# A change to a kernel

A Trainium2 kernel in raw Bass for eight cores. Each change is traced through the code before it is run; then its result is given, and at the end why.

## The inputs

From the reference program:

~~~python
kernel_name = 'mk_seq_postln_d1_jaxref_2048_dfad7b'
def setup_inputs(seed: int = 0):
    np.random.seed(seed)
    _w = jnp.asarray
    def _L0_attn_setup():
        import jax, jax.numpy as jnp
        import numpy as np
        NUM_HEADS = 16
        NUM_KV_HEADS = 4
        HEAD_DIM = 128
        ROPE_THETA = 10000.0
        def rope_cos_sin(seq_len):
            inv_freq = 1.0 / ROPE_THETA ** (jnp.arange(0, HEAD_DIM, 2, dtype=jnp.float32) / HEAD_DIM)
            t = jnp.arange(seq_len, dtype=jnp.float32)
            freqs = jnp.outer(t, inv_freq)
            return (jnp.cos(freqs), jnp.sin(freqs))
        def apply_rope(x, cos, sin):
            B, H, S, D = x.shape
            xr = x.reshape(B, H, S, D // 2, 2)
            x_real, x_imag = (xr[..., 0], xr[..., 1])
            c = cos[None, None, :, :]
            s = sin[None, None, :, :]
            rot_real = x_real * c - x_imag * s
            rot_imag = x_real * s + x_imag * c
            return jnp.stack([rot_real, rot_imag], axis=-1).reshape(B, H, S, D)
        key = jax.random.key(seed)
        ks = jax.random.split(key, 5)
        H = 2048
        kvd = NUM_KV_HEADS * HEAD_DIM
        sc = 1.0 / np.sqrt(H)
        return {'hidden_states': jax.random.normal(ks[0], (2, 2048, H), dtype=jnp.float32), 'Wq': jax.random.normal(ks[1], (H, H), dtype=jnp.float32) * sc, 'Wk': jax.random.normal(ks[2], (H, kvd), dtype=jnp.float32) * sc, 'Wv': jax.random.normal(ks[3], (H, kvd), dtype=jnp.float32) * sc, 'Wo': jax.random.normal(ks[4], (H, H), dtype=jnp.float32) * sc}
    _L0_attn_in = _L0_attn_setup()
    def _L0_ffn_setup():
        import jax, jax.numpy as jnp
        import numpy as np
        B, S, D = (4, 2048, 2048)
        E, F, K = (8, 1024, 2)
        SF = 1024
        EPS = 1e-06
        def _rmsnorm(x, w, eps=EPS):
            var = jnp.mean(x * x, axis=-1, keepdims=True)
            return x * jax.lax.rsqrt(var + eps) * w
        key = jax.random.key(seed)
        ks = jax.random.split(key, 9)
        g = lambda k, shape, scale: jax.random.normal(k, shape, jnp.float32) * scale
        return {'x': g(ks[0], (B, S, D), 1.0), 'rms_weight': jnp.ones((D,), jnp.float32), 'router_w': g(ks[1], (D, E), 0.02), 'w_gate': g(ks[2], (E, D, F), 0.02), 'w_up': g(ks[3], (E, D, F), 0.02), 'w_down': g(ks[4], (E, F, D), 0.02), 'sw_gate': g(ks[5], (D, SF), 0.02), 'sw_up': g(ks[6], (D, SF), 0.02), 'sw_down': g(ks[7], (SF, D), 0.02)}
    _L0_ffn_in = _L0_ffn_setup()
    _d = {
        "L0_attn_hidden_states": _L0_attn_in["hidden_states"],
        "L0_attn_Wq": _L0_attn_in["Wq"],
        "L0_attn_Wk": _L0_attn_in["Wk"],
        "L0_attn_Wv": _L0_attn_in["Wv"],
        "L0_attn_Wo": _L0_attn_in["Wo"],
        "L0_ffn_rms_weight": _L0_ffn_in["rms_weight"],
        "L0_ffn_router_w": _L0_ffn_in["router_w"],
        "L0_ffn_w_gate": _L0_ffn_in["w_gate"],
        "L0_ffn_w_up": _L0_ffn_in["w_up"],
        "L0_ffn_w_down": _L0_ffn_in["w_down"],
        "L0_ffn_sw_gate": _L0_ffn_in["sw_gate"],
        "L0_ffn_sw_up": _L0_ffn_in["sw_up"],
        "L0_ffn_sw_down": _L0_ffn_in["sw_down"],
    }
    _x0 = _d["L0_attn_hidden_states"]
    _d["L0_attn_hidden_states"] = jax.random.normal(jax.random.fold_in(jax.random.key(seed), 1), (2, 8192, 2048), dtype=_x0.dtype)
    del _x0
    return _d
~~~

## The kernel

This version passes the check below. Parts that the changes do not touch are left out, as marked.

~~~python
import numpy as np
import ml_dtypes
import concourse.bass as bass
import concourse.mybir as mybir
from concourse.bass_utils import run_bass_kernel_spmd
from contextlib import ExitStack
F32 = mybir.dt.float32
BF16 = mybir.dt.bfloat16
U32 = mybir.dt.uint32
AF = mybir.ActivationFunctionType
ALU = mybir.AluOpType
AX = mybir.AxisListType
S, D, HD, NH, NKV = 8192, 2048, 128, 16, 4
KVD = NKV * HD
TME = 2048
NCH = S // 128
NMY = TME // 128
# ... lines 18 to 25 stand in the diff
SBUF_TOP = 229312
SBUF_BYTES = SBUF_TOP
def build_nc():
    nc = bass.Bass("TRN2", target_bir_lowering=False)
    din = {}
    def dI(name, shape, dt=F32):
        din[name] = nc.dram_tensor(name, list(shape), dt, kind="ExternalInput").ap()
        return din[name]
    xT = dI("xT", (16, 128, 8192))
    xmine = dI("xmine", (TME, D))
    wq = dI("wq", (4, 128, 8192))
    wk = dI("wk", (128, 8192)); wv = dI("wv", (128, 8192))
    rope = dI("rope", (16, 128, 1024))
    wo = dI("wo", (NH, 128, D))
    rw = dI("rw", (D,))
# ... lines 41 to 47 stand in the diff
    r_sp = nc.dram_tensor("r_sp", [16, 2048], F32, kind="Internal").ap()
    at_sp = nc.dram_tensor("at_sp", [NH, 128, TME], BF16, kind="Internal").ap()
# ... lines 50 to 57 stand in the diff
        o = (galloc_off[0] + align - 1) // align * align
        galloc_off[0] = o + nb
        return nc.alloc_sbuf_tensor_at(name, list(shape), dt, offset=o)
    cexpb = galloc("cexpb", (128, 1), F32)
    R0 = (galloc_off[0] + 63) // 64 * 64
    p8 = nc.alloc_psum_tensor("p8", [128, 4096], F32)
    bank = [p8[:, i * 512:(i + 1) * 512] for i in range(8)]
    names = ("init ld_wk ld_wv ld_wq0 ld_wq1 ld_wq2 ld_wq3 ld_x0 ld_x1 ld_x2 ld_x3 "
             "ld_tab0 ld_tab1 kq kqfree rm v vfree rope st_q0 st_q1 "
             "ld_qb0 ld_qb1 ld_qb2 sel s ex av avc add strip accm zc1 st_z ld_z zred zrec st_r ld_r nrm "
             "st_a0 st_a1 st_a2 st_a3 "
             "ld_c zt st_zt ld_rt ld_s0 ld_s1 ld_s2 ld_s3 ld_s4 ld_s5 ld_s6 ld_s7 ld_wo pc ld_xr0 ld_xr1 ld_xr2 ld_at0 ld_at1 ld_rwb wo x1p ln sq sq2 x1n h st_x1_0 st_x1_1 st_x1_2 "
# ... lines 70 to 76 stand in the diff
    S_ = {n: stack.enter_context(nc.semaphore(n)) for n in names}
    def at_off(name, shape, dt, off):
        assert off % 64 == 0 and off + {F32: 4, U32: 4, BF16: 2}[dt] * int(np.prod(shape[1:])) <= SBUF_TOP, name
        return nc.alloc_sbuf_tensor_at(name, list(shape), dt, offset=off)
    kt_own = at_off("kt_own", (128, 4 * 2048), BF16, R0)
    v_own = at_off("v_own", (128, 16 * 512), BF16, R0 + 16384)
    BIG = R0 + 32768
# ... lines 84 to 86 left out
    R3 = BIG + 98304
# ... lines 88 to 96 left out
    NB = 8
    qb = [at_off(f"qb{i}", (128, 4 * 512), BF16, R3 + 4096 * i) for i in range(3)]
    o2 = R3 + 12288
# ... lines 100 to 124 left out
    h_t = [at_off(f"h{i}", (128, 2048), BF16, BIG + 36864 + 4096 * i) for i in range(3)]
    rw_b = at_off("rw_b", (128, 2048), F32, BIG + 86016)
    hT = at_off("hT", (128, 2 * 16384), BF16, R3)
    a_sh = at_off("a_sh", (128, NFC * 2048), BF16, R0)
    ring = [at_off(f"ring{i}", (128, 4096), BF16, BIG + 8192 * i) for i in range(12)]
# ... lines 130 to 137 stand in the diff
        o = (small[0] + 63) // 64 * 64
        small[0] = o + {F32: 4, U32: 4, BF16: 2}[dt] * int(np.prod(shape[1:]))
# ... lines 140 to 146 stand in the diff
    l_bn = [tail(f"l_bn{i}", (128, 24), F32) for i in range(2)]
    s_u = [tail(f"s_u{i}", (128, NMY), U32) for i in range(2)]
    widx = tail("widx", (128, NBL * 12), U32)
    r_w1 = tail("r_w1", (128, NMY), F32)
    r_w2 = tail("r_w2", (128, NMY), F32)
# ... lines 152 to 169 stand in the diff
        KQ0.append(KQ0[-1] + (4 if kind == "kv" else 16))
    def x_slot(t):
        return xsl[t] if t < 4 else xsl[t % 2]
# ... lines 173 to 186 left out
    def pe_p1(e):
        nv = 0
        for s, (kind, t) in enumerate(STEPS):
            x = x_slot(t)
            x_loaded(e, t)
            if kind == "kv":
                if s == 0:
                    e.wait_ge(S_["ld_wk"], 16)
                for h in range(4):
                    n = KQ0[s] + h
                    e.wait_ge(S_["kqfree"], max(0, n - 3))
                    for j in range(NJ):
                        ins = e.matmul(bank[n % 4], wk_sb[:, j * 512 + h * 128:j * 512 + (h + 1) * 128],
                                       x[:, j * 512:(j + 1) * 512], start=(j == 0), stop=(j == NJ - 1))
                    ins.then_inc(S_["kq"], 1)
                if s == 0:
                    e.wait_ge(S_["ld_wv"], 16)
                for c in range(4):
                    e.wait_ge(S_["vfree"], max(0, nv - 3))
                    for j in range(NJ):
                        ins = e.matmul(bank[4 + nv % 4], x[:, j * 512 + c * 128:j * 512 + (c + 1) * 128],
                                       wv_sb[:, j * 512:(j + 1) * 512], start=(j == 0), stop=(j == NJ - 1))
                    ins.then_inc(S_["v"], 1)
                    nv += 1
            else:
                for h in range(NH):
# ... lines 213 to 216 left out
                    for j in range(NJ):
                        o = (h // 4) * 8192 + j * 512 + (h % 4) * 128
                        ins = e.matmul(bank[n % 4], wq_sb[:, o:o + 128],
                                       x[:, j * 512:(j + 1) * 512], start=(j == 0), stop=(j == NJ - 1))
                    ins.then_inc(S_["kq"], 1)
    def pe_av(e, n):
        u, i = n // NG, n % NG
        g, eb = u // 16, expS[n % NB]
# ... lines 225 to 227 left out
        for k, kc in enumerate(chunks(i)):
            ins = e.matmul(bank[6], v_of(g, kc), eb[:, k * 512:(k + 1) * 512],
                           start=(kc == 0), stop=(kc == 63))
        ins.then_inc(S_["av"], 1)
    def pe_strips(e, n):
# ... lines 233 to 238 left out
        for m in range(lo, i + 1):
            k = 2 if m < 21 else 0
            st = m - lo
            ins = e.matmul(bank[7][32 * st:32 * st + 32, :], e_bf[:, 32 * (u % 4):32 * (u % 4) + 32],
# ... lines 243 to 245 left out
        ins.then_inc(S_["strip"], 1)
    def pe_acc(e, u):
        e.wait_ge(S_["add"], 21 * (u + 1))
        for k in range(2):
            ins = e.matmul(bank[7][32 * k:32 * k + 32, :], e_f[:, 32 * (u % 4):32 * (u % 4) + 32],
                           acc[u % 2][:, k * 512:(k + 1) * 512], start=False, stop=(u % 4 == 3),
                           tile_position=(0, 32 * k))
        ins.then_inc(S_["accm"], 1)
    def pe_p2(e):
        e.wait_ge(S_["sel"], 4)
        for n in range(NG * UNITS + 2):
            u, i = n // NG, n % NG
            if n < NG * UNITS:
# ... lines 259 to 262 left out
                for k, kc in enumerate(chunks(i)):
                    ins = e.matmul(bank[3 * (n % 2) + k], kt_of(g, kc),
                                   qb[b % 3][:, hh * 512:(hh + 1) * 512],
                                   start=True, stop=True)
                ins.then_inc(S_["s"], 1)
# ... lines 268 to 273 left out
    def pe_wo(e, t, half):
# ... lines 275 to 281 left out
        for n in range(2):
            o = 1024 * half + 512 * n
            for h in range(NH):
                ins = e.matmul(bank[2 * half + n],
                               at_b[p % 2][:, h * 256 + (t % 2) * 128:h * 256 + (t % 2) * 128 + 128],
                               wo_h[h][:, o:o + 512], start=(h == 0), stop=(h == NH - 1))
        ins.then_inc(S_["wo"], 1)
    def pe_tr(e, t):
        e.wait_ge(S_["h"], t + 1)
        for half in range(2):
            e.wait_ge(S_["hT"], max(0, 2 * (t - 1) + half + 1))
            for j in range(8):
                ins = e.transpose(bank[4 + half][:, j * 64:(j + 1) * 64].bitcast(BF16),
                                  h_t[t % 3][:, half * 1024 + j * 128:half * 1024 + (j + 1) * 128],
                                  c_id[:])
            ins.then_inc(S_["tr"], 1)
    def pe_logits(e, t):
        e.wait_ge(S_["hT"], 2 * t + 2)
        o = (t // 8) * 16384 + (t % 8) * 128
        for j in range(NJ):
            ins = e.matmul(bank[7][:, t * 8:(t + 1) * 8], hT[:, o + j * 1024:o + j * 1024 + 128],
                           rtw_b[:, j * 8:(j + 1) * 8], start=(j == 0), stop=(j == NJ - 1))
        ins.then_inc(S_["lg"], 1)
# ... lines 305 to 316 left out
    def pe_gu_shared(e, half, fc):
        n = 8 * half + fc
        if half == 0:
            e.wait_ge(S_[f"ld_s{fc}"], 16)
        w = ring[fc]
        for m in range(2):
            e.wait_ge(S_["sil" if m == 0 else "act"], max(0, 2 * n if m == 0 else n))
            for j in range(NJ):
                for q in range(2):
                    o = half * 16384 + j * 1024 + q * 512
                    ins = e.matmul(bank[2 * m + q], w[:, m * 2048 + j * 128:m * 2048 + (j + 1) * 128],
                                   hT[:, o:o + 512], start=(j == 0), stop=(j == NJ - 1))
            ins.then_inc(S_["gu"], 1)
    def pe_places(e):
        e.wait_ge(S_["mask"], 1)
        e.matmul(bank[6][:, 0:128], c_tri[:], r_m[:], start=True, stop=True)
        e.matmul(bank[6][:, 128:256], c_one[:], r_m[:], start=True, stop=True).then_inc(S_["plc"], 1)
    def pe_p4(e):
        for half in range(2):
            for fc in range(NFC):
                pe_gu_shared(e, half, fc)
                if half == 0 and fc == 0:
                    pe_places(e)
# ... lines 340 to 380 stand in the diff
    def pe_p6(e):
        for t in range(NMY):
            for n in range(4):
                w = piece(e, QF + n)
                if t >= 2:
                    e.wait_ge(S_["sum1"], 2 * (t - 2) + n // 2 + 1)
# ... lines 387 to 394 stand in the diff
                ins.then_inc(S_["sd"], 1)
    def tensor_prog(e):
# ... lines 397 to 402 left out
    def act_p1(e):
        nv = 0
        for kind, t in STEPS:
            for c in range(4 if kind == "kv" else 0):
# ... lines 407 to 409 left out
                e.copy(v[:].rearrange("p (h x) -> p h x", h=4)[:, :, kc * 128:(kc + 1) * 128],
                       bank[4 + nv % 4].rearrange("p (h x) -> p h x", h=4)).then_inc(S_["vfree"], 1)
                nv += 1
    def act_p2(e):
        for n in range(NG * UNITS):
            w = 512 * len(chunks(n % NG))
            e.wait_ge(S_["s"], n + 1)
            if n >= NB:
                e.wait_ge(S_["strip"], strips_done(n - NB))
                m = n - NB
                e.wait_ge(S_["add"], 21 * (m // NG) + min(m % NG + 1, 21))
            p = 1536 * (n % 2)
            e.activation(expS[n % NB][:, 0:w], p8[:, p:p + w], AF.Exp, bias=-SHIFT,
                         scale=float(HD ** -0.5)).then_inc(S_["ex"], 1)
# ... lines 424 to 445 left out
    def act_p4(e):
        e.wait_ge(S_["rt"], 2)
        e.activation(r_p[:], r_p[:], AF.Exp).then_inc(S_["rexp"], 1)
        for n in range(16):
            for q in range(2):
# ... lines 451 to 470 stand in the diff
            e.activation(l_s[t % 2][:, 0:1], l_s[t % 2][:, 6:7], AF.Sqrt).then_inc(S_["sq2"], 1)
            e.wait_ge(S_["ln2"], LNS2 * (t + 1))
# ... lines 473 to 482 left out
    def dve_p1(e):
        nq = 0
        for s, (kind, t) in enumerate(STEPS):
            cs, sn = tab[s % 2][:, 0:512], tab[s % 2][:, 512:1024]
            e.wait_ge(S_[f"ld_tab{s % 2}"], 16 * (s // 2 + 1))
            for h in range(4 if kind == "kv" else NH):
# ... lines 489 to 492 left out
                e.tensor_tensor(rm1[:], b, cs, ALU.mult).then_inc(S_["rm"], 1)
                e.tensor_tensor(rm2[0:64, :], b[64:128, :], sn[64:128, :], ALU.mult
                                ).then_inc(S_["rm"], 1)
                e.tensor_tensor(rm2[64:128, :], b[0:64, :], sn[0:64, :], ALU.mult).then_inc(S_["kqfree"], 1)
                if kind == "kv":
                    dst = (kt_own[:, h * 2048 + t * 512:h * 2048 + (t + 1) * 512] if t < 4 else
                           kt_rest[:, h * 6144 + (t - 4) * 512:h * 6144 + (t - 3) * 512])
                else:
                    dst = qst[nq % 2][:]
# ... lines 502 to 505 left out
                e.tensor_tensor(dst, rm1[:], rm2[:], ALU.add).then_inc(S_["rope"], 1)
    def dve_zsum(e, b):
        e.wait_ge(S_["accm"], 4 * (b + 1))
        e.wait_ge(S_["st_z"], 16 * b)
        e.tensor_copy(zs[:], bank[7]).then_inc(S_["zc1"], 1)
# ... lines 511 to 530 left out
    def dve_p2(e):
# ... lines 532 to 538 left out
        for u in range(UNITS):
            for i in range(21):
# ... lines 541 to 544 left out
                if i == 0:
                    e.wait_ge(S_["accm"], max(0, u - 1))
                    e.tensor_copy(acc[u % 2][:], expS[n % NB][:, 0:1024]).then_inc(S_["add"], 1)
                else:
                    e.wait_ge(S_["add"], 21 * u + i)
                    e.tensor_tensor(acc[u % 2][:], acc[u % 2][:], expS[n % NB][:, 0:1024], ALU.add
                                    ).then_inc(S_["add"], 1)
# ... lines 552 to 554 left out
            e.tensor_copy(avr[u % 4][:], bank[6]).then_inc(S_["avc"], 1)
        for i in (3, 9, 15):
            dve_tail(e, 15, i)
    def dve_x1(e, t):
# ... lines 559 to 561 left out
        for half in range(2):
            xs = x[:, half * 1024:(half + 1) * 1024]
            e.wait_ge(S_["wo"], 2 * t + half + 1)
            e.tensor_tensor(xs, xs, p8[:, half * 1024:(half + 1) * 1024], ALU.add).then_inc(S_["x1p"], 1)
# ... lines 566 to 573 left out
        e.tensor_scalar(s[:, 6:7], s[:, 5:6], 1e-5, None, ALU.add).then_inc(S_["ln"], 1)
# ... lines 575 to 577 left out
        e.tensor_scalar(s[:, 7:8], s[:, 5:6], s[:, 1:2], 1e-6, ALU.mult, ALU.add).then_inc(S_["ln"], 1)
# ... lines 579 to 581 left out
        e.tensor_scalar(s[:, 3:4], s[:, 4:5], s[:, 0:1], -1.0, ALU.mult, ALU.mult).then_inc(S_["ln"], 1)
    def dve_h(e, t):
# ... lines 584 to 588 left out
        e.scalar_tensor_tensor(h_t[t % 3][:], xr[t % 3][:], l_s[t % 2][:, 1:2], rw_b[:],
                               ALU.mult, ALU.mult).then_inc(S_["h"], 1)
# ... lines 591 to 596 left out
    def t8(ap):
        return ap.rearrange("p (t x) -> p t x", x=8)
    def over8(ap):
        return ap.unsqueeze(2).broadcast_to([128, NMY, 8])
    def overt(ap):
        return ap.unsqueeze(1).broadcast_to([128, NMY, 8])
    def dve_route(e):
# ... lines 604 to 606 left out
        e.tensor_reduce(r_v1[:], t8(lg), AX.X, ALU.max).then_inc(rt, 1)
        e.wait_ge(rt, 1)
        e.tensor_tensor(t8(r_p[:]), t8(lg), over8(r_v1[:]), ALU.subtract).then_inc(rt, 1)
        e.wait_ge(S_["rexp"], 1)
        e.tensor_reduce(r_v2[:], t8(r_p[:]), AX.X, ALU.add).then_inc(rt, 1)
# ... lines 612 to 614 left out
        e.tensor_tensor(t8(r_p[:]), t8(r_p[:]), over8(r_v2[:]), ALU.mult).then_inc(rt, 1)
        e.wait_ge(rt, 5)
        e.tensor_reduce(r_v1[:], t8(r_p[:]), AX.X, ALU.max).then_inc(rt, 1)
        e.wait_ge(rt, 6)
        e.tensor_tensor(t8(r_c[:]), t8(r_p[:]), over8(r_v1[:]), ALU.is_equal).then_inc(rt, 1)
        e.wait_ge(rt, 7)
        e.tensor_tensor(t8(r_c[:]), t8(r_c[:]), overt(c_f[:, 0:8]), ALU.mult).then_inc(rt, 1)
        e.wait_ge(rt, 8)
        e.tensor_reduce(r_x[:], t8(r_c[:]), AX.X, ALU.max).then_inc(rt, 1)
        e.wait_ge(rt, 9)
        e.tensor_tensor(t8(r_o1[:]), t8(r_c[:]), over8(r_x[:]), ALU.is_equal).then_inc(rt, 1)
        e.wait_ge(rt, 10)
        e.scalar_tensor_tensor(r_p[:], r_o1[:], -2.0, r_p[:], ALU.mult, ALU.add).then_inc(rt, 1)
        e.wait_ge(rt, 11)
        e.tensor_reduce(r_v2[:], t8(r_p[:]), AX.X, ALU.max).then_inc(rt, 1)
        e.wait_ge(rt, 12)
        e.tensor_tensor(t8(r_c[:]), t8(r_p[:]), over8(r_v2[:]), ALU.is_equal).then_inc(rt, 1)
        e.wait_ge(rt, 13)
        e.tensor_tensor(t8(r_c[:]), t8(r_c[:]), overt(c_f[:, 0:8]), ALU.mult).then_inc(rt, 1)
        e.wait_ge(rt, 14)
        e.tensor_reduce(r_x[:], t8(r_c[:]), AX.X, ALU.max).then_inc(rt, 1)
        e.wait_ge(rt, 15)
        e.tensor_tensor(t8(r_o2[:]), t8(r_c[:]), over8(r_x[:]), ALU.is_equal).then_inc(rt, 1)
        e.wait_ge(rt, 16)
        e.tensor_tensor(r_m[:], r_o1[:], r_o2[:], ALU.add).then_inc(S_["mask"], 1)
        e.tensor_tensor(r_x[:], r_v1[:], r_v2[:], ALU.add).then_inc(rt, 1)
# ... lines 641 to 643 left out
        e.tensor_tensor(r_w1[:], r_v1[:], r_x[:], ALU.mult).then_inc(rt, 1)
        e.tensor_tensor(r_w2[:], r_v2[:], r_x[:], ALU.mult).then_inc(rt, 1)
    def dve_places(e):
        pt = S_["pt"]
        pre, tot = bank[6][:, 0:128], bank[6][:, 128:256]
        e.memset(r_exc[:, 0:8], 0.0).then_inc(pt, 1)
        e.wait_ge(S_["plc"], 1)
        for t in range(NMY):
            e.wait_ge(pt, t + 1)
# ... lines 653 to 678 stand in the diff
            e.wait_ge(pt, P + 3 * k + 1)
            e.tensor_reduce(sf[:], t8(r_c[:]), AX.X, ALU.add).then_inc(pt, 1)
# ... lines 681 to 695 stand in the diff
                        ).then_inc(S_["widx"], 1)
    def dve_p4(e):
# ... lines 698 to 700 left out
        for n in range(16):
            half, fc = n // 8, n % 8
            e.wait_ge(S_["gu"], 2 * n + 2)
            e.wait_ge(S_["sil"], 2 * n + 2)
            o = fc * 2048 + half * 1024
            e.tensor_tensor(a_sh[:, o:o + 1024], sil[n % 2][:], p8[:, 1024:2048], ALU.mult
                            ).then_inc(S_["act"], 1)
            if n == 0:
# ... lines 709 to 727 stand in the diff
            L = LNS2 * t
            e.wait_ge(S_[f"ld_xo{t % 4}"], 16 * (t // 4 + 1))
            for half in range(2):
# ... lines 731 to 733 left out
                e.tensor_tensor(xs, xs, p8[:, o:o + 1024], ALU.add).then_inc(S_["sum1"], 1)
            for k in range(2):
# ... lines 736 to 738 left out
                e.scalar_tensor_tensor(x[:], yg[2 * (t % 4) + k][:], (r_w1, r_w2)[k][:, t:t + 1], x[:],
                                       ALU.mult, ALU.add).then_inc(S_["sum2"], 1)
# ... lines 741 to 747 left out
            e.tensor_scalar(s[:, 6:7], s[:, 5:6], 1e-5, None, ALU.add).then_inc(S_["ln2"], 1)
# ... lines 749 to 763 left out
        for s, (kind, t) in enumerate(STEPS):
# ... lines 765 to 780 left out
                    in_=q_sp[4 * g:4 * g + 4, :, qt * 512:(qt + 1) * 512].rearrange("h p q -> p h q")
                    ).then_inc(S_[f"ld_qb{b % 3}"], 16)
# ... lines 783 to 791 stand in the diff
            g, qt = b // 4, b % 4
            if 1 <= b <= 13:
# ... lines 794 to 807 left out
            e.dma_start(out=rb[:], in_=r_sp[b].partition_broadcast(128)).then_inc(S_["ld_r"], 16)
            for hh in range(4):
# ... lines 810 to 815 stand in the diff
                sp_at_load(e, 0)
    def sp_xr(e, t):
# ... lines 818 to 834 left out
    def sp_p3(e):
# ... lines 836 to 838 left out
        for t in range(2, NMY):
            sp_xr(e, t)
# ... lines 841 to 854 stand in the diff
        for fc in range(NFC):
            if fc == 4:
# ... lines 857 to 859 left out
            e.dma_start(out=ring[fc][:], in_=we_sp[(96 + fc) * 128:(97 + fc) * 128, :]
                        ).then_inc(S_[f"ld_s{fc}"], 16)
# ... lines 862 to 866 left out
    def sp_p5(e):
        sp_hs(e, 0)
        sp_hs(e, 1)
# ... lines 870 to 879 stand in the diff
        else:
            e.wait_ge(S_[f"st_o{t % 4}"], 16 * (t // 4))
# ... lines 882 to 907 left out
    def pool_w(e, dst, src, name):
        e.dma_start(out=dst.rearrange("p (a n) -> p a n", n=2048),
                    in_=src.rearrange("p (a n) -> p a n", n=2048)).then_inc(S_[name], 16)
# ... lines 911 to 919 left out
            pool_x(e, t)
    def pool_p2(e):
# ... lines 922 to 927 stand in the diff
        for h in range(NH):
            e.dma_start(out=wo_h[h][:], in_=wo[h]).then_inc(S_["ld_wo"], 16)
    def pool_p3(e):
        for t in range(NMY):
# ... lines 932 to 934 left out
            e.wait_ge(S_["h"], t + 1)
            e.dma_start(out=h_sp[t * 128:(t + 1) * 128, :], in_=h_t[t % 3][:]
# ... lines 937 to 943 stand in the diff
                e.indirect_dma_start(out=hs_sp, out_offset=bass.IndirectOffsetOnAxis(
                    ap=s_u[k][:, t:t + 1], axis=0), in_=hrow[t % 8][:], in_offset=None
                    ).then_inc(S_[f"sc{t // 8}"], 16)
    def pool_free(e, q):
# ... lines 948 to 950 left out
        elif q < 20:
            e.wait_ge(S_["gu"], 16 + 2 * (q - 12) + 2)
        else:
            b, i = (q - 20) // 12, (q - 20) % 12
# ... lines 955 to 961 stand in the diff
            e.indirect_dma_start(out=ring[q % 12][:], out_offset=None, in_=we_sp,
                                 in_offset=bass.IndirectOffsetOnAxis(ap=widx[:, q - 8:q - 7], axis=0)
                                 ).then_inc(S_[f"ld_p{q % 12}"], 16)
    def pool_p6(e):
        for n in range(4):
# ... lines 967 to 974 stand in the diff
            for k in range(2):
                e.indirect_dma_start(out=yg[2 * (t % 4) + k][:], out_offset=None, in_=y_sp,
                                     in_offset=bass.IndirectOffsetOnAxis(ap=s_u[k][:, t:t + 1], axis=0)
# ... lines 978 to 993 left out
def kernel(L0_attn_hidden_states, L0_attn_Wq, L0_attn_Wk, L0_attn_Wv, L0_attn_Wo,
# ... lines 995 to 997 left out
        return np.asarray(a, dtype=np.float32)
# ... lines 999 to 1012 left out
        return np.concatenate([f32(experts), f32(shared)[None]], axis=0)
# ... lines 1014 to 1016 left out
    gu = np.concatenate([cols(with_shared(L0_ffn_w_gate, L0_ffn_sw_gate), 128),
                         cols(with_shared(L0_ffn_w_up, L0_ffn_sw_up), 128)], axis=3)
    dn = cols(with_shared(L0_ffn_w_down, L0_ffn_sw_down), 512)
# ... lines 1020 to 1023 left out
    tables = np.concatenate([np.concatenate([cb, cb], 0).reshape(128, 16, 512),
                             np.concatenate([sb, -sb], 0).reshape(128, 16, 512)], axis=2)
    tables = tables.transpose(1, 0, 2).astype(np.float32)
    cst_b = np.concatenate([np.eye(128), np.triu(np.ones((128, 128)), 1), np.ones((128, 128))],
# ... lines 1028 to 1034 stand in the diff
    nc = build_nc()
    in_maps = []
    for c in range(8):
# ... lines 1038 to 1054 left out
~~~

## The check

Each version is built for the chip and then run in the instruction-level simulator with its race detector on. The run must end, and the outputs must be finite and agree with the reference within bounds. A version can fail by a data race, a semaphore race, a deadlock, NaN or inf, wrong values, a read of memory that it has not written, or a refusal by the build. The simulator fills memory that was never written with NaN and refuses most reads of bytes that still belong to an earlier tile. The race detector takes semaphore waits and drains, with what follows from them, as order. Queue order serves between TensorE's matmuls and transposes, except in the row-tile case below; on another engine it does not order a compute instruction's write after an earlier compute instruction's read, whatever the distance. It also counts as data races, when nothing orders them, two engines on one PSUM bank and 32-partition quadrant, reads included; two matmuls from different row tiles of one tiling mode into one bank and quadrant; and two Pool instructions in which different Q7 cores both read or both write the same 16 partitions, the cores being counted from each operand's start partition. A wait on an engine's compute instruction covers its earlier compute instructions. Most reads of SBUF or PSUM bytes last written under another tensor's name are refused, padding included.

## Change 1, to the kernel above

~~~diff
--- before.py
+++ after.py
@@ -18,8 +18,12 @@
 NJ = D // 128
 E, F = 8, 1024
 NFC = F // 128
-BT = 512
-NBL = 15
+BLK = [((512 * (i // 2), 512) if i % 2 == 0 else (4096 + 256 * (i // 2), 256)) for i in range(15)]
+NBL = len(BLK)
+NROW = 8 * 512 + 7 * 256
+K0 = [0]
+for _, ntok in BLK:
+    K0.append(K0[-1] + ntok // 32)
 SHIFT = 12.0
 THETA = 10000.0
 SBUF_BASE = 16576
@@ -41,7 +45,7 @@
     rtw = dI("rtw", (128, NJ * E))
     we = dI("we", (108, 128, 4096))
     cst_b = dI("cst_b", (128, 384), BF16)
-    cst_f = dI("cst_f", (128, 35))
+    cst_f = dI("cst_f", (128, 43))
     dout = nc.dram_tensor("out", [TME, D], F32, kind="ExternalOutput").ap()
     q_sp = nc.dram_tensor("q_sp", [NH, 128, TME], BF16, kind="Internal").ap()
     z_sp = nc.dram_tensor("z_sp", [16, 128, 512], F32, kind="Internal").ap()
@@ -50,8 +54,8 @@
     we_sp = nc.dram_tensor("we_sp", [108 * 128, 4096], BF16, kind="Internal").ap()
     x1_sp = nc.dram_tensor("x1_sp", [TME, D], F32, kind="Internal").ap()
     h_sp = nc.dram_tensor("h_sp", [TME, D], BF16, kind="Internal").ap()
-    hs_sp = nc.dram_tensor("hs_sp", [NBL * BT, D], BF16, kind="Internal").ap()
-    y_sp = nc.dram_tensor("y_sp", [NBL * BT, D], BF16, kind="Internal").ap()
+    hs_sp = nc.dram_tensor("hs_sp", [NROW, D], BF16, kind="Internal").ap()
+    y_sp = nc.dram_tensor("y_sp", [NROW, D], BF16, kind="Internal").ap()
     galloc_off = [SBUF_BASE]
     def galloc(name, shape, dt, align=64):
         nb = {F32: 4, BF16: 2}[dt] * int(np.prod(shape[1:]))
@@ -70,7 +74,7 @@
              "st_h0 st_h1 st_h2 tr hT lg rt rexp mask plc pt widx "
              "ld_hr0 ld_hr1 ld_hr2 ld_hr3 ld_hr4 ld_hr5 ld_hr6 ld_hr7 sc0 sc1 "
              "ld_p0 ld_p1 ld_p2 ld_p3 ld_p4 ld_p5 ld_p6 ld_p7 ld_p8 ld_p9 ld_p10 ld_p11 "
-             "gu sil act ld_hs0 ld_hs1 dn evA evD st_y0 st_y1 st_y2 st_y3 "
+             "gu sil act ld_hs0 ld_hs1 hst hse dn evA evD st_y0 st_y1 st_y2 st_y3 st_y4 st_y5 st_y6 st_y7 "
              "ld_xo0 ld_xo1 ld_xo2 ld_xo3 sd sum1 sum2 ld_yg0 ld_yg1 ld_yg2 ld_yg3 ld_yg4 ld_yg5 ld_yg6 "
              "ld_yg7 ln2 out st_o0 st_o1 st_o2 st_o3 bar").split()
     stack = ExitStack()
@@ -130,8 +134,9 @@
     hrow = [at_off(f"hrow{i}", (128, 2048), BF16, BIG + 65536 + 4096 * i) for i in range(8)]
     yg = [at_off(f"yg{i}", (128, 2048), BF16, BIG + 4096 * i) for i in range(8)]
     hs_t = [at_off(f"hs{i}", (128, 8192), BF16, R3 + 16384 * i) for i in range(2)]
-    a_t = [at_off(f"a{i}", (128, NFC * 512), BF16, R3 + 32768 + 8192 * i) for i in range(2)]
-    y_t = [at_off(f"y{i}", (128, 2048), BF16, R3 + 49152 + 4096 * i) for i in range(4)]
+    hs_r = at_off("hs_r", (128, 8192), BF16, R3 + 32768)
+    a_t = at_off("a", (128, NFC * 512), BF16, R3 + 49152)
+    y_t = [at_off(f"y{i}", (128, 512), BF16, R3 + 57344 + 1024 * i) for i in range(8)]
     xo = [at_off(f"xo{i}", (128, 2048), F32, R3 + 8192 * i) for i in range(4)]
     small = [o2 + 2048 + 384 + 8192 + 768]
     def tail(name, shape, dt):
@@ -140,7 +145,7 @@
         return at_off(name, shape, dt, o)
     c_b = tail("c_b", (128, 384), BF16)
     c_id, c_tri, c_one = c_b[:, 0:128], c_b[:, 128:256], c_b[:, 256:384]
-    c_f = tail("c_f", (128, 35), F32)
+    c_f = tail("c_f", (128, 43), F32)
     rtw_b = tail("rtw_b", (128, NJ * E), BF16)
     zt = tail("zt", (128, D), BF16)
     l_s = [tail(f"l_s{i}", (128, 8), F32) for i in range(2)]
@@ -152,18 +157,22 @@
     r_v1 = tail("r_v1", (128, NMY), F32)
     r_v2 = tail("r_v2", (128, NMY), F32)
     r_x = tail("r_x", (128, NMY), F32)
-    r_u = tail("r_u", (128, E), F32)
-    r_end = tail("r_end", (128, E), F32)
+    r_n = {k: tail(f"r_{k}", (128, E), F32) for k in ("a", "odd", "pend", "oend", "slot", "row", "A", "T", "C", "f")}
+    r_x1 = tail("r_x1", (128, 2), F32)
     r_eb = tail("r_eb", (128, NBL), F32)
     r_exc = tail("r_exc", (128, 17 * E), F32)
     r_m = tail("r_m", (128, 128), BF16)
     r_o1 = tail("r_o1", (128, 128), F32)
     r_o2 = tail("r_o2", (128, 128), F32)
     r_p = tail("r_p", (128, 128), F32)
+    assert small[0] <= SBUF_TOP - 2048
+    sil1 = at_off("sil1", (128, 1024), BF16, SBUF_TOP - 2048)
     small[0] = R3 + 65536
     r_c = tail("r_c", (128, 128), F32)
-    sil = [tail(f"sil{i}", (128, 1024), BF16) for i in range(2)] if o2 + 10240 + 384 + 768 - R3 - 65536 > 4700 else [
-        tail("sil0", (128, 1024), BF16), at_off("sil1", (128, 1024), BF16, SBUF_TOP - 2048)]
+    r_e1 = tail("r_e1", (128, E * NBL), F32)
+    r_e2 = r_c[:, 0:E * NBL]
+    sil = [tail("sil0", (128, 1024), BF16), sil1]
+    assert small[0] <= o2 + 2048 + 384 + 8192 + 768
     STEPS = [("kv", t) for t in range(4)] + [("q", t) for t in range(4)] + [("kv", t) for t in range(4, 16)]
     KQ0 = [0]
     for kind, t in STEPS:
@@ -340,41 +349,65 @@
     def piece(e, q):
         e.wait_ge(S_[f"ld_p{q % 12}"], 16 * ((q - 8) // 12 + 1))
         return ring[q % 12]
+    def pe_hs(e, b, fc):
+        nt = BLK[b][1]
+        src = hs_t[1] if b == 0 else hs_r
+        g = 8 * b + fc
+        e.wait_ge(S_[f"ld_hs{b % 2}"], 16 * (b // 2 + 1))
+        if fc >= 4 or b <= 1:
+            e.wait_ge(S_["hse"], max(0, g - 3))
+        if fc < 4 and b >= 2:
+            e.wait_ge(S_["evA"], K0[b - 1] // 2)
+            e.wait_ge(S_["evD"], K0[b - 1] // 2)
+        ps = bank[4 + fc % 4].bitcast(BF16)
+        for jj in range(2):
+            for tt in range(nt // 128):
+                o = tt * 2048 + (2 * fc + jj) * 128
+                ins = e.transpose(ps[:, jj * nt + tt * 128:jj * nt + (tt + 1) * 128], src[:, o:o + 128], c_id)
+        ins.then_inc(S_["hst"], 1)
     def pe_block_gu(e, b):
-        e.wait_ge(S_[f"ld_hs{b % 2}"], 16 * (b // 2 + 1))
+        nt = BLK[b][1]
         for fc in range(NFC):
             n = 8 * b + fc
             w = piece(e, 8 + 12 * b + fc)
+            if fc == 0:
+                e.wait_ge(S_["hse"], 8 * (b + 1))
             for m in range(2):
                 if m == 0:
                     e.wait_ge(S_["sil"], SIL0 + max(0, n - 1))
                 else:
                     e.wait_ge(S_["act"], ACT0 + max(0, n - 1))
                 for j in range(NJ):
-                    ins = e.matmul(bank[2 * m + n % 2],
+                    ins = e.matmul(bank[2 * m + n % 2][:, 0:nt],
                                    w[:, m * 2048 + j * 128:m * 2048 + (j + 1) * 128],
-                                   hs_t[b % 2][:, j * 512:(j + 1) * 512],
+                                   hs_t[b % 2][:, j * nt:(j + 1) * nt],
                                    start=(j == 0), stop=(j == NJ - 1))
                 ins.then_inc(S_["gu"], 1)
+            if b + 1 < NBL:
+                pe_hs(e, b + 1, fc)
     def pe_block_down(e, b):
+        nt = BLK[b][1]
+        if b + 1 < NBL:
+            e.wait_ge(S_["hse"], 8 * (b + 2))
         for n in range(4):
             w = piece(e, 8 + 12 * b + 8 + n)
             parts = (range(0, 7), range(7, 8)) if n == 0 else (range(8),)
             for part in parts:
-                for tt in range(4):
-                    k = 16 * b + 4 * n + tt
+                for tt in range(nt // 128):
+                    k = K0[b] + (nt // 128) * n + tt
                     if part[0] == 0:
                         e.wait_ge(S_["act"], ACT0 + 8 * b + 7)
                         e.wait_ge(S_["evA" if k % 2 == 0 else "evD"], max(0, k // 2 - 1))
                     else:
                         e.wait_ge(S_["act"], ACT0 + 8 * (b + 1))
                     for fc in part:
-                        ins = e.matmul(bank[4 + tt],
-                                       a_t[b % 2][:, fc * 512 + tt * 128:fc * 512 + (tt + 1) * 128],
+                        ins = e.matmul(bank[4 + k % 4], a_t[:, fc * 512 + tt * 128:fc * 512 + (tt + 1) * 128],
                                        w[:, fc * 512:(fc + 1) * 512], start=(fc == 0), stop=(fc == 7))
                     if part[-1] == 7:
                         ins.then_inc(S_["dn"], 1)
     def pe_p5(e):
+        for fc in range(NFC):
+            pe_hs(e, 0, fc)
         for b in range(NBL):
             pe_block_gu(e, b)
             pe_block_down(e, b)
@@ -387,8 +420,8 @@
                 elif t == 0:
                     e.wait_ge(S_["act"], ACT0 + 8 * NBL)
                 else:
-                    e.wait_ge(S_["evA"], 8 * NBL)
-                    e.wait_ge(S_["evD"], 8 * NBL)
+                    e.wait_ge(S_["evA"], K0[NBL] // 2)
+                    e.wait_ge(S_["evD"], K0[NBL] // 2)
                 for fc in range(NFC):
                     ins = e.matmul(bank[4 * (t % 2) + n], a_sh[:, fc * 2048 + t * 128:fc * 2048 + (t + 1) * 128],
                                    w[:, fc * 512:(fc + 1) * 512], start=(fc == 0), stop=(fc == 7))
@@ -451,20 +484,29 @@
                 e.wait_ge(S_["gu"], 2 * n + 1)
                 e.wait_ge(S_["act"], max(0, n - 1))
                 e.activation(sil[n % 2][:, q * 512:(q + 1) * 512], bank[q], AF.Silu).then_inc(S_["sil"], 1)
+    def act_hs(e, b, fc):
+        nt = BLK[b][1]
+        e.wait_ge(S_["hst"], 8 * b + fc + 1)
+        if fc == 0:
+            e.wait_ge(S_["gu"], 16 if b == 0 else 32 + 16 * max(0, b - 1))
+        e.copy(hs_t[b % 2][:, 2 * fc * nt:(2 * fc + 2) * nt], bank[4 + fc % 4].bitcast(BF16)[:, 0:2 * nt]
+               ).then_inc(S_["hse"], 1)
     def act_p5(e):
+        for fc in range(NFC):
+            act_hs(e, 0, fc)
         for b in range(NBL):
+            nt = BLK[b][1]
             for fc in range(NFC):
                 n = 8 * b + fc
                 e.wait_ge(S_["gu"], 32 + 2 * n + 1)
                 e.wait_ge(S_["act"], ACT0 + max(0, n - 1))
-                e.activation(sil[n % 2][:, 0:512], bank[n % 2], AF.Silu).then_inc(S_["sil"], 1)
-            for k in range(16):
-                if k % 2 == 0:
-                    n, tt = k // 4, k % 4
-                    e.wait_ge(S_["dn"], 16 * b + k + 1)
-                    if n == 0:
-                        e.wait_ge(S_[f"st_y{tt}"], 16 * b)
-                    e.copy(y_t[tt][:, n * 512:(n + 1) * 512], bank[4 + tt]).then_inc(S_["evA"], 1)
+                e.activation(sil[n % 2][:, 0:nt], bank[n % 2][:, 0:nt], AF.Silu).then_inc(S_["sil"], 1)
+                if b + 1 < NBL:
+                    act_hs(e, b + 1, fc)
+            for k in range(K0[b], K0[b + 1], 2):
+                e.wait_ge(S_["dn"], k + 1)
+                e.wait_ge(S_[f"st_y{k % 8}"], 16 * (k // 8))
+                e.copy(y_t[k % 8][:], bank[4 + k % 4]).then_inc(S_["evA"], 1)
     def act_p6(e):
         for t in range(NMY):
             e.wait_ge(S_["ln2"], LNS2 * t + 6)
@@ -653,26 +695,61 @@
             e.tensor_tensor(r_exc[:, 8 * t + 8:8 * t + 16], r_exc[:, 8 * t:8 * t + 8],
                             tot[:, 8 * t:8 * t + 8], ALU.add).then_inc(pt, 1)
         n_e = r_exc[:, 128:136]
+        N = r_n
         e.wait_ge(pt, 17)
-        e.tensor_scalar(r_u[:], n_e, 0.0, None, ALU.is_gt).then_inc(pt, 1)
-        for k in range(1, TME // BT):
-            e.wait_ge(pt, 17 + k)
-            e.scalar_tensor_tensor(r_u[:], n_e, float(BT * k), r_u[:], ALU.is_gt, ALU.add).then_inc(pt, 1)
-        P = 17 + TME // BT
+        e.tensor_scalar(N["odd"][:], n_e, 0.0, None, ALU.is_gt).then_inc(pt, 1)
+        e.tensor_scalar(N["a"][:], n_e, 256.0, None, ALU.is_gt).then_inc(pt, 1)
+        for i, k in enumerate((3, 5, 7)):
+            e.wait_ge(pt, 19 + i)
+            e.scalar_tensor_tensor(N["a"][:], n_e, 256.0 * k, N["a"][:], ALU.is_gt, ALU.add).then_inc(pt, 1)
+        for i, k in enumerate((2, 4, 6)):
+            e.wait_ge(pt, 22 + i)
+            e.scalar_tensor_tensor(N["odd"][:], n_e, 256.0 * k, N["odd"][:], ALU.is_gt, ALU.add
+                                   ).then_inc(pt, 1)
+        e.wait_ge(pt, 25)
+        e.tensor_tensor(N["odd"][:], N["odd"][:], N["a"][:], ALU.subtract).then_inc(pt, 1)
+        e.wait_ge(pt, 26)
+        e.tensor_copy(N["pend"][:], N["a"][:]).then_inc(pt, 1)
+        e.tensor_copy(N["oend"][:], N["odd"][:]).then_inc(pt, 1)
+        for x in range(1, 8):
+            e.wait_ge(pt, 26 + 2 * x)
+            e.tensor_tensor(N["pend"][:, x:x + 1], N["pend"][:, x - 1:x], N["a"][:, x:x + 1], ALU.add
+                            ).then_inc(pt, 1)
+            e.tensor_tensor(N["oend"][:, x:x + 1], N["oend"][:, x - 1:x], N["odd"][:, x:x + 1], ALU.add
+                            ).then_inc(pt, 1)
+        P = 42
         e.wait_ge(pt, P)
-        e.tensor_copy(r_end[:], r_u[:]).then_inc(pt, 1)
-        for x in range(1, 8):
-            e.wait_ge(pt, P + x)
-            e.tensor_tensor(r_end[:, x:x + 1], r_end[:, x - 1:x], r_u[:, x:x + 1], ALU.add).then_inc(pt, 1)
-        P += 8
-        e.wait_ge(pt, P)
-        e.tensor_tensor(r_u[:], r_end[:], r_u[:], ALU.subtract).then_inc(pt, 1)
-        e.wait_ge(pt, P + 1)
-        e.tensor_scalar(r_u[:], r_u[:], float(BT), None, ALU.mult).then_inc(pt, 1)
+        e.tensor_scalar(r_x1[:, 0:1], N["pend"][:, 7:8], -8.0, 0.0, ALU.add, ALU.max).then_inc(pt, 1)
+        e.tensor_scalar(r_x1[:, 1:2], N["pend"][:, 7:8], 512.0, -7680.0, ALU.mult, ALU.add).then_inc(pt, 1)
+        e.tensor_tensor(N["A"][:], N["pend"][:], N["a"][:], ALU.subtract).then_inc(pt, 1)
+        e.tensor_tensor(N["slot"][:], N["oend"][:], N["odd"][:], ALU.subtract).then_inc(pt, 1)
+        e.tensor_scalar(N["T"][:], N["a"][:], 512.0, None, ALU.mult).then_inc(pt, 1)
+        e.wait_ge(pt, P + 5)
+        e.tensor_scalar(N["A"][:], N["A"][:], 512.0, None, ALU.mult).then_inc(pt, 1)
+        e.tensor_scalar(r_x1[:, 0:1], r_x1[:, 0:1], 2.0, None, ALU.mult).then_inc(pt, 1)
+        e.wait_ge(pt, P + 7)
+        e.tensor_scalar(N["slot"][:], N["slot"][:], r_x1[:, 0:1], None, ALU.add).then_inc(pt, 1)
+        e.wait_ge(pt, P + 8)
+        e.tensor_scalar(N["f"][:], N["slot"][:], 7.0, None, ALU.is_ge).then_inc(pt, 1)
+        e.tensor_scalar(N["row"][:], N["slot"][:], 256.0, 4096.0, ALU.mult, ALU.add).then_inc(pt, 1)
+        e.tensor_scalar(N["C"][:], N["slot"][:], 256.0, r_x1[:, 1:2], ALU.mult, ALU.add).then_inc(pt, 1)
+        e.wait_ge(pt, P + 11)
+        e.tensor_tensor(N["C"][:], N["C"][:], N["f"][:], ALU.mult).then_inc(pt, 1)
+        e.wait_ge(pt, P + 12)
+        e.tensor_tensor(N["row"][:], N["row"][:], N["C"][:], ALU.add).then_inc(pt, 1)
+        e.wait_ge(pt, P + 13)
+        e.tensor_tensor(N["C"][:], N["row"][:], N["T"][:], ALU.subtract).then_inc(pt, 1)
+        e.wait_ge(pt, P + 14)
+        e.tensor_tensor(N["C"][:], N["C"][:], N["A"][:], ALU.subtract).then_inc(pt, 1)
         e.tensor_tensor(r_p[:], r_exc[:, 0:128], pre, ALU.add).then_inc(pt, 1)
-        e.wait_ge(pt, P + 3)
-        e.tensor_tensor(t8(r_p[:]), t8(r_p[:]), overt(r_u[:]), ALU.add).then_inc(pt, 1)
-        P += 4
+        e.wait_ge(pt, P + 16)
+        e.tensor_tensor(t8(r_c[:]), t8(r_p[:]), overt(N["T"][:]), ALU.is_ge).then_inc(pt, 1)
+        e.wait_ge(pt, P + 17)
+        e.tensor_tensor(t8(r_c[:]), t8(r_c[:]), overt(N["C"][:]), ALU.mult).then_inc(pt, 1)
+        e.tensor_tensor(t8(r_p[:]), t8(r_p[:]), overt(N["A"][:]), ALU.add).then_inc(pt, 1)
+        e.wait_ge(pt, P + 19)
+        e.tensor_tensor(r_p[:], r_p[:], r_c[:], ALU.add).then_inc(pt, 1)
+        P += 20
         for k, (o, sf, su) in enumerate(((r_o1, r_v1, s_u[0]), (r_o2, r_v2, s_u[1]))):
             e.wait_ge(pt, P + 3 * k)
             e.tensor_tensor(r_c[:], o[:], r_p[:], ALU.mult).then_inc(pt, 1)
@@ -681,15 +758,31 @@
             e.wait_ge(pt, P + 3 * k + 2)
             e.tensor_copy(su[:], sf[:]).then_inc(pt, 1)
         P += 6
+        def eb(ap):
+            return ap.rearrange("p (x b) -> p x b", b=NBL)
+        def overb(ap):
+            return ap.unsqueeze(2).broadcast_to([128, E, NBL])
+        first = c_f[:, 20:20 + NBL].unsqueeze(1).broadcast_to([128, E, NBL])
         e.wait_ge(pt, P)
-        e.tensor_scalar(r_eb[:], c_f[:, 20:20 + NBL], r_end[:, 0:1], None, ALU.is_ge).then_inc(pt, 1)
-        for x in range(1, 8):
-            e.wait_ge(pt, P + x)
-            e.scalar_tensor_tensor(r_eb[:], c_f[:, 20:20 + NBL], r_end[:, x:x + 1], r_eb[:],
-                                   ALU.is_ge, ALU.add).then_inc(pt, 1)
+        e.tensor_tensor(N["T"][:], N["T"][:], N["A"][:], ALU.add).then_inc(pt, 1)
+        e.tensor_tensor(eb(r_e1[:]), first, overb(N["A"][:]), ALU.is_ge).then_inc(pt, 1)
+        e.wait_ge(pt, P + 2)
+        e.tensor_tensor(eb(r_e2), first, overb(N["T"][:]), ALU.is_lt).then_inc(pt, 1)
+        e.wait_ge(pt, P + 3)
+        e.tensor_tensor(r_e1[:], r_e1[:], r_e2, ALU.mult).then_inc(pt, 1)
+        e.wait_ge(pt, P + 4)
+        e.tensor_tensor(eb(r_e2), first, overb(N["row"][:]), ALU.is_equal).then_inc(pt, 1)
+        e.wait_ge(pt, P + 5)
+        e.tensor_tensor(eb(r_e2), eb(r_e2), overb(N["odd"][:]), ALU.mult).then_inc(pt, 1)
+        e.wait_ge(pt, P + 6)
+        e.tensor_tensor(r_e1[:], r_e1[:], r_e2, ALU.add).then_inc(pt, 1)
+        e.wait_ge(pt, P + 7)
+        e.tensor_tensor(eb(r_e1[:]), eb(r_e1[:]), overb(c_f[:, 35:43]), ALU.mult).then_inc(pt, 1)
         e.wait_ge(pt, P + 8)
-        e.tensor_scalar(r_eb[:], r_eb[:], 7.0, 1536.0, ALU.min, ALU.mult).then_inc(pt, 1)
+        e.tensor_reduce(r_eb[:], r_e1[:].rearrange("p (x b) -> p b x", b=NBL), AX.X, ALU.add).then_inc(pt, 1)
         e.wait_ge(pt, P + 9)
+        e.tensor_scalar(r_eb[:], r_eb[:], 1536.0, None, ALU.mult).then_inc(pt, 1)
+        e.wait_ge(pt, P + 10)
         e.tensor_tensor(widx[:].rearrange("p (b x) -> p b x", x=12),
                         r_eb[:].unsqueeze(2).broadcast_to([128, NBL, 12]),
                         c_f[:, 8:20].unsqueeze(1).broadcast_to([128, NBL, 12]), ALU.add
@@ -709,19 +802,18 @@
                 dve_places(e)
     def dve_p5(e):
         for b in range(NBL):
-            e.wait_ge(S_["dn"], max(0, 16 * (b - 1)))
+            nt = BLK[b][1]
+            e.wait_ge(S_["dn"], K0[b])
             for fc in range(NFC):
                 n = 8 * b + fc
                 e.wait_ge(S_["gu"], 32 + 2 * n + 2)
                 e.wait_ge(S_["sil"], SIL0 + n + 1)
-                e.tensor_tensor(a_t[b % 2][:, fc * 512:(fc + 1) * 512], sil[n % 2][:, 0:512],
-                                bank[2 + n % 2], ALU.mult).then_inc(S_["act"], 1)
-            for k in range(1, 16, 2):
-                n, tt = k // 4, k % 4
-                e.wait_ge(S_["dn"], 16 * b + k + 1)
-                if n == 0:
-                    e.wait_ge(S_[f"st_y{tt}"], 16 * b)
-                e.tensor_copy(y_t[tt][:, n * 512:(n + 1) * 512], bank[4 + tt]).then_inc(S_["evD"], 1)
+                e.tensor_tensor(a_t[:, fc * 512:fc * 512 + nt], sil[n % 2][:, 0:nt],
+                                bank[2 + n % 2][:, 0:nt], ALU.mult).then_inc(S_["act"], 1)
+            for k in range(K0[b] + 1, K0[b + 1], 2):
+                e.wait_ge(S_["dn"], k + 1)
+                e.wait_ge(S_[f"st_y{k % 8}"], 16 * (k // 8))
+                e.tensor_copy(y_t[k % 8][:], bank[4 + k % 4]).then_inc(S_["evD"], 1)
     def dve_p6(e):
         for t in range(NMY):
             x, s, bn = xo[t % 4], l_s[t % 2], l_bn[t % 2]
@@ -783,9 +875,6 @@
     def sp_p2(e):
         e.dma_start(out=c_b[:], in_=cst_b).then_inc(S_["ld_c"], 16)
         e.dma_start(out=c_f[:], in_=cst_f).then_inc(S_["ld_c"], 16)
-        e.wait_ge(S_["zt"], 1)
-        for i in range(NBL * BT // 128):
-            e.dma_start(out=hs_sp[i * 128:(i + 1) * 128, :], in_=zt[:]).then_inc(S_["st_zt"], 16)
         for b in range(3):
             sp_qb(e, b)
         for b in range(16):
@@ -810,6 +899,9 @@
                 e.wait_ge(S_["nrm"], 4 * b + hh + 1)
                 e.dma_start(out=at_sp[4 * g + hh][:, qt * 512:(qt + 1) * 512],
                             in_=att[hh][:]).then_inc(S_[f"st_a{hh}"], 16)
+            e.wait_ge(S_["zt"], 1)
+            for i in range(4 * b, min(4 * b + 4, NROW // 128)):
+                e.dma_start(out=hs_sp[i * 128:(i + 1) * 128, :], in_=zt[:]).then_inc(S_["st_zt"], 16)
             if b == 12:
                 sp_xr(e, 0)
                 sp_xr(e, 1)
@@ -841,14 +933,19 @@
             if t % 2 == 0 and t < 14:
                 sp_at_load(e, t // 2 + 1)
     def sp_hs(e, b):
+        row, nt = BLK[b]
+        dst = hs_t[1] if b == 0 else hs_r
         if b == 0:
             e.wait_ge(S_["sc0"], 16 * 16)
             e.wait_ge(S_["sc1"], 16 * 16)
             e.wait_ge(S_["gu"], 16)
-        elif b >= 2:
-            e.wait_ge(S_["gu"], 32 + 16 * (b - 1))
-        e.dma_start(out=hs_t[b % 2][:].rearrange("p (j n) -> p j n", n=512),
-                    in_=hs_sp[b * 512:(b + 1) * 512, :], transpose=True).then_inc(S_[f"ld_hs{b % 2}"], 16)
+        elif b == 1:
+            e.wait_ge(S_["gu"], 32)
+        else:
+            e.wait_ge(S_["hst"], 8 * b)
+        e.dma_start(out=dst[:, 0:nt * 16].rearrange("p (t n) -> p t n", n=2048),
+                    in_=hs_sp[row:row + nt, :].rearrange("(t p) n -> p t n", p=128)
+                    ).then_inc(S_[f"ld_hs{b % 2}"], 16)
     def sp_p4(e):
         e.wait_ge(S_["pc"], 16 * 108)
         e.wait_ge(S_["wo"], 2 * NMY)
@@ -870,10 +967,13 @@
         for b in range(NBL):
             if b + 2 < NBL:
                 sp_hs(e, b + 2)
-            for tt in range(4):
-                e.wait_ge(S_["evA" if tt % 2 == 0 else "evD"], 8 * b + 6 + tt // 2 + 1)
-                r0 = b * 512 + tt * 128
-                e.dma_start(out=y_sp[r0:r0 + 128, :], in_=y_t[tt][:]).then_inc(S_[f"st_y{tt}"], 16)
+            row, nt = BLK[b]
+            for k in range(K0[b], K0[b + 1]):
+                n, tt = (k - K0[b]) // (nt // 128), (k - K0[b]) % (nt // 128)
+                e.wait_ge(S_["evA" if k % 2 == 0 else "evD"], k // 2 + 1)
+                r0 = row + tt * 128
+                e.dma_start(out=y_sp[r0:r0 + 128, n * 512:(n + 1) * 512], in_=y_t[k % 8][:]
+                            ).then_inc(S_[f"st_y{k % 8}"], 16)
     def sp_x1_back(e, t):
         if t < 4:
             e.wait_ge(S_["gu"], 32 + 16 * NBL)
@@ -922,6 +1022,7 @@
         e.memset(zt[:], 0.0).then_inc(S_["zt"], 1)
         e.dma_start(out=rtw_b[:], in_=rtw).then_inc(S_["ld_rt"], 16)
         for m in range(108):
+            e.wait_ge(S_["s"], 9 * m)
             e.dma_start(out=we_sp[m * 128:(m + 1) * 128, :].rearrange("p (a n) -> p a n", n=2048),
                         in_=we[m].rearrange("p (a n) -> p a n", n=2048)).then_inc(S_["pc"], 16)
         e.wait_ge(S_["av"], NG * 48)
@@ -937,7 +1038,7 @@
                         ).then_inc(S_[f"st_h{t % 3}"], 16)
     def pool_p4(e):
         e.wait_ge(S_["widx"], 1)
-        e.wait_ge(S_["st_zt"], 16 * (NBL * BT // 128))
+        e.wait_ge(S_["st_zt"], 16 * (NROW // 128))
         for t in range(NMY):
             e.wait_ge(S_[f"ld_hr{t % 8}"], 16 * (t // 8 + 1))
             for k in range(2):
@@ -955,7 +1056,7 @@
             if i < 8:
                 e.wait_ge(S_["gu"], 32 + 16 * b + 2 * i + 2)
             else:
-                e.wait_ge(S_["dn"], 16 * b + 4 * (i - 8) + 4)
+                e.wait_ge(S_["dn"], K0[b] + (BLK[b][1] // 128) * (i - 7))
     def pool_p5(e):
         for q in range(8, QF):
             pool_free(e, q)
@@ -967,8 +1068,8 @@
             pool_free(e, QF + n)
             e.dma_start(out=ring[(QF + n) % 12][:], in_=we_sp[(104 + n) * 128:(105 + n) * 128, :]
                         ).then_inc(S_[f"ld_p{(QF + n) % 12}"], 16)
-        for tt in range(4):
-            e.wait_ge(S_[f"st_y{tt}"], 16 * NBL)
+        for i in range(8):
+            e.wait_ge(S_[f"st_y{i}"], 16 * (K0[NBL] // 8))
         for t in range(NMY):
             if t >= 4:
                 e.wait_ge(S_["sum2"], 2 * (t - 3))
@@ -1028,7 +1129,8 @@
                            axis=1).astype(ml_dtypes.bfloat16)
     rows = np.arange(128)[:, None]
     cst_f = np.concatenate([np.tile(8 - np.arange(8), (128, 1)), rows + 128 * np.arange(12)[None, :],
-                            np.tile(np.arange(NBL), (128, 1))], axis=1).astype(np.float32)
+                            np.tile([row for row, _ in BLK], (128, 1)), np.tile(np.arange(8), (128, 1))],
+                           axis=1).astype(np.float32)
     def x_tiles(xb):
         return xb.reshape(16, 512, NJ, 128).transpose(0, 3, 2, 1).reshape(16, 128, 8192)
     xts = [x_tiles(x[b]) for b in range(2)]
~~~

### Trace

1. Inventory, in diff order.
 - `BLK`/`K0`: fifteen blocks, 512 and 256 tokens alternating. `NROW` sizes `hs_sp` and `y_sp`. `cst_f` grows to 43 columns.
 - Semaphores `hst`, `hse` and `st_y4..7` are new.
 - SBUF: `hs_r`, one `a_t`, eight 512-wide `y_t`, `r_n`, `r_x1`, `r_e1`, `r_e2` over `r_c`, and a moved `sil`.
 - PE: `pe_hs` transposes into banks 4-7. ACT: `act_hs` copies them out. The down banks become `4 + k % 4`.
 - DVE: `dve_places` is rewritten, and `dve_p5` is re-counted.
 - SP: zero stores are spread over the attention loop, `sp_hs` becomes a plain DMA, and y stores go per piece.
 - Pool: the weight cast is paced by `s`, and waits are re-counted.

2. Constants. `K0` steps by 16 and 8, so K0 = 0, 16, 24, 40, ..., 184, every entry a multiple of 8. 184 // 8 = 23 stores per `st_y`, matching `16 * (K0[NBL] // 8)`; 184 // 2 = 92 on each of `evA` and `evD`. The last 256 block, i=13, has rows 5632..5887, and NROW is 5888. Zero stores number 46, issued by b=11, and Pool waits for 16*46. These counts agree.

3. Space. `tail` pads to 64 bytes. With R0 = 16640, R3 = 147712. The first tail run adds up to 10048 bytes: 768+192+256+4096+128+256+128+768+128+192+640+64+64+576+256+1536. It starts at o2+11392 and must end by 227264. The second run is 512+512+2048 = 3072 from R3+65536 and must end by o2+11392. Both fit if o2-R3 lies in 57216..58112. The full definition of o2 is in omitted lines. The visible shapes suggest 12288 + 24576 + 8192 + 8192 + 4096 = 57344, assuming fp32 `acc` and `avr` and bf16 `att`. That gives ends of 226496 and 216320 against 227264 and 216448. Probable, not proven, with two asserts on it.

4. Aliases of hT (R3..R3+65536, half 0 in the first 32768 bytes). `hs_t[0]` and `hs_t[1]` lie in half 0: `sp_hs(0)` and `act_hs(0,0)` both wait `gu` 16, the end of shared half 0. `hs_r` lies in half 1, and `sp_hs(1)` waits `gu` 32. `a_t` and `y_t` are first written after `gu` 34 and later. Closed.

5. Do transposes overwrite a live bank in 4-7? For b=0, bank 6 was read by `dve_places` and bank 7 by routing; `ld_hs0` follows `sc0`/`sc1`, which follow `widx`, the last of that DVE work. For b=0 and 1, `hse >= g-3` proves the copy of g-4 done. For block 2, `fc < 4` waits `evA` and `evD` for K0[1]//2 = 8, all of block 0's evictions. `fc >= 4`, g=20, waits `hse` 17, which is the copy of g=16 in the same bank. In the other direction, `pe_block_down(b)` waits `hse` 8*(b+2). Block 14 has no following transposes. Inside down, k reuses the bank of k-4, whose eviction is number k//2-1 on its engine, exactly the wait. Each reader and writer of a bank is separated by a semaphore, as the Trainium skill's PSUM page demands per bank and quadrant.

6. Does `act_hs` overwrite operands still being read? Block 1 writes `hs_t[1]`, block 0's transpose source; its `hst` 9 wait covers block 0's eight transpose groups. Block 2 writes `hs_t[0]` after `gu` 48, all of block 0's matmuls. Block 14 waits `gu` 32+208 = 240, the end of block 12. PE reads only after `hse` 8*(b+1). `hs_r` is reloaded after `hst` 8*b. Layout: `ps` column jj*nt+tt*128 copies to (2*fc+jj)*nt, which the matmul reads as j*nt. 2*512 bf16 is 2048 bytes, one bank. The output is bf16 at unit step with even runs, the case the PSUM page gives as landing correctly.

7. `a_t` is single. DVE waits `dn` K0[b], so the previous block's down matmuls are finished. `y_t[k % 8]` is rewritten after `st_y{k%8}` reaches 16*(k//8), and SP stores k only after its eviction count k//2+1. One store per semaphore is in flight at a time. No race found here.

8. Is there a cycle? SP at b waits `hst` 8*(b+2) before storing block b. Eviction k needs store k-8, earlier in SP's order. ACT issues `act_hs(b+1, fc)` right after silu n; PE's transpose fc follows the matmuls that silu needs. Pool's pacing reaches `s` 963, below the 22*48 = 1056 units it already waits on in `av`, and no printed attention wait depends on `pc`. No cycle is visible.

9. `dve_places` counts. 17 after the prefix loop; `a`/`odd` reach 25, subtract 26, copies 28, scans 42 = P. The next groups end at 47, 49, 50, 53, 54, 55, 56, 58, 59, 61 and 62, matching P+5 through P+20. The slot loop ends at 68, the final chain at 78 = P+10. Every in-place write follows a wait covering its earlier readers: `T` changes after 68, `r_c` is reused as `r_e2` after its last reduce, and `C` is rewritten only after 55. Each scratch is written before it is read.

10. Values. n in (256,768] gives a=1; n in (512,768] adds odd=1; n > 1792 gives a=4, odd=0. Total units, the sum of ceil(n/256), stay at or below 23, the capacity. With an eighth odd, row = 4096+512*slot+512*p-7680 = 512*(p+slot-7), a free large block since p <= 7. Tokens of rank >= T get row+rank-T. The block table tests `A <= first < A+T`, which covers both halves of a surplus pair, or `first == row` with odd. Unused blocks give expert 0, a valid index, on zeroed rows. Values hold.

11. Tail phase. `xo` reuses `hs_t` after `gu` 32+16*15; `pe_p6` waits 92 on each eviction counter; `pool_free` uses K0[b]+(nt/128)*(i-7), the pieces finished with that slot. Zero stores read `zt` after `zt` >= 1, and scatter waits on them. These close.

12. The riskiest new access is the transposes sharing banks 4-7 with the down projection, closed by `e.wait_ge(S_["hse"], 8 * (b + 2))` and the `evA`/`evD` waits on K0[b-1]//2. No fault was found in the printed lines; what remains is the unseen o2 and its narrow asserts. A pass is forecast.

Verdict before the run: it passes the check (chance of passing: 84 in 100).

### Result

The version passed the check. It also gave the right result on a Trainium2 chip.

## Why change 1 passed

A near version failed with a data race:

~~~text
RaceCondition: Single-core race (core 0)
WRITE(r_e2_193) without proper synchronization with prior op WRITE(sil1_196) which is Activation instruction #1540, but this WRITE is only synchronized with Activation instructions through #1539.
Prior Instruction I-32659 : ACT Activation out=[dt.bfloat16@sil1_196_set:[[1024, 128], [1, 512]]] in=[dt.float32@p8_set:[[4096, 128], [1, 512]], 0, 1, 0] func=ActivationFunctionType.Silu  update:S[sil]++1
Current Instruction I-39945 : DVE TensorTensor out=[dt.float32@r_e2_193_set:[[120, 128], [1, 120]]] in=[dt.float32@c_f_160_set+20:[[43, 128], [0, 8], [1, 15]], dt.float32@r_T_182_set:[[8, 128], [1, 8], [0, 15]]] op=AluOpType.is_lt  update:S[pt]++1
~~~

From that version to this one (the hunks that bear on the fault; 3 others are left out):

~~~diff
--- before.py
+++ after.py
@@ -166,10 +166,12 @@
     r_o2 = tail("r_o2", (128, 128), F32)
     r_p = tail("r_p", (128, 128), F32)
-    r_e1 = tail("r_e1", (128, E * NBL), F32)
-    r_e2 = tail("r_e2", (128, E * NBL), F32)
+    assert small[0] <= SBUF_TOP - 2048
+    sil1 = at_off("sil1", (128, 1024), BF16, SBUF_TOP - 2048)
     small[0] = R3 + 65536
     r_c = tail("r_c", (128, 128), F32)
-    sil = [tail(f"sil{i}", (128, 1024), BF16) for i in range(2)] if o2 + 10240 + 384 + 768 - R3 - 65536 > 4700 else [
-        tail("sil0", (128, 1024), BF16), at_off("sil1", (128, 1024), BF16, SBUF_TOP - 2048)]
+    r_e1 = tail("r_e1", (128, E * NBL), F32)
+    r_e2 = r_c[:, 0:E * NBL]
+    sil = [tail("sil0", (128, 1024), BF16), sil1]
+    assert small[0] <= o2 + 2048 + 384 + 8192 + 768
     STEPS = [("kv", t) for t in range(4)] + [("q", t) for t in range(4)] + [("kv", t) for t in range(4, 16)]
     KQ0 = [0]
@@ -766,13 +768,13 @@
         e.tensor_tensor(eb(r_e1[:]), first, overb(N["A"][:]), ALU.is_ge).then_inc(pt, 1)
         e.wait_ge(pt, P + 2)
-        e.tensor_tensor(eb(r_e2[:]), first, overb(N["T"][:]), ALU.is_lt).then_inc(pt, 1)
+        e.tensor_tensor(eb(r_e2), first, overb(N["T"][:]), ALU.is_lt).then_inc(pt, 1)
         e.wait_ge(pt, P + 3)
-        e.tensor_tensor(r_e1[:], r_e1[:], r_e2[:], ALU.mult).then_inc(pt, 1)
+        e.tensor_tensor(r_e1[:], r_e1[:], r_e2, ALU.mult).then_inc(pt, 1)
         e.wait_ge(pt, P + 4)
-        e.tensor_tensor(eb(r_e2[:]), first, overb(N["row"][:]), ALU.is_equal).then_inc(pt, 1)
+        e.tensor_tensor(eb(r_e2), first, overb(N["row"][:]), ALU.is_equal).then_inc(pt, 1)
         e.wait_ge(pt, P + 5)
-        e.tensor_tensor(eb(r_e2[:]), eb(r_e2[:]), overb(N["odd"][:]), ALU.mult).then_inc(pt, 1)
+        e.tensor_tensor(eb(r_e2), eb(r_e2), overb(N["odd"][:]), ALU.mult).then_inc(pt, 1)
         e.wait_ge(pt, P + 6)
-        e.tensor_tensor(r_e1[:], r_e1[:], r_e2[:], ALU.add).then_inc(pt, 1)
+        e.tensor_tensor(r_e1[:], r_e1[:], r_e2, ALU.add).then_inc(pt, 1)
         e.wait_ge(pt, P + 7)
         e.tensor_tensor(eb(r_e1[:]), eb(r_e1[:]), overb(c_f[:, 35:43]), ALU.mult).then_inc(pt, 1)
~~~

The layout was the tightest place. `sil1` sits at `SBUF_TOP - 2048` = 227264, and the first `tail` run grows toward it. `at_off` only bounds a tensor by `SBUF_TOP`, so an overlap with `sil1` is not refused. This version ends the run after `r_p`, guarded by `assert small[0] <= SBUF_TOP - 2048`, and moves `r_e1` beside `r_c`, with `r_e2 = r_c[:, 0:E * NBL]`.

The near version put both scratches at the end of that run. With the inferred o2 = R3+57344, `r_e2` would lie at 227008..227488, 224 bytes into `sil1`. The message names that pair.

Nothing orders it. `dve_places` runs at n=0, when DVE has waited only for `sil` 2. The SiLU of n=1 needs only `act` >= 0 and `gu` >= 3. The ACT write, n=1 and q=0 (it fills the first 512 columns of `sil1`, and n=3 would need `act` 2), is #1540, one past the #1539 that DVE had waited for. In the passing kernel `r_c` is DVE scratch, last read before the slot loop ends at `pt` 68, and the `r_e2` writes follow that.

The near diff also splits `ld_hs`. The message says nothing of that; not run alone.

The trace in hindsight. No step's conclusion is false. One clause of step 9 is inexact: `C` is rewritten not only after 55 but also before it, by the product with `f` in place after `pt` P + 11 = 53, a wait that covers its earlier accesses. Step 3 decided the matter: its 10048 bytes recount, giving an end of 226496 against 227264, and the second run ends at 216320 against 216448. It rested on the left-out definition of o2, and said so; the two asserts passing settles that o2-R3 lies in 57216..58112. The near message fits 57344 too, since the two scratches of 480 bytes, the second aligned to 64, take the run to 227488, past 227264. The trace did not name the concurrent SiLU writes as what an overlap would race with; step 12 ranked the PSUM sharing higher. Step 8 took 22 for `NG`, whose line is left out. Steps 5, 6 and 10 and the counts of step 9 recount correctly. Their waits on `hse`, `evA`, `evD`, `hst` and `pt` held in the run.

To carry over. When scratch tensors are added at the end of a hand-placed SBUF run, add up the bytes against every tensor at a fixed address above it, not only against the top of memory. Then check which engine writes that neighbour meanwhile.
